# A change to a kernel

A Trainium2 kernel in raw Bass. Each change is traced through the code before it is run; then its result is given, and at the end why.

## The inputs

From the reference program:

~~~python
kernel_name = 'mk_gnn_preln_d4_gnn_r8_73d48a'
~~~

The reference program's inputs, by name, type and shape:

~~~text
x: float32 [6250, 64]
src: int32 [200000]
dst: int32 [200000]
edge_attr_64: float32 [200000, 64]
edge_weight: float32 [200000]
L0_gnn_W1: float32 [64, 64]
L0_gnn_b1: float32 [64]
L0_gnn_W2: float32 [64, 64]
L0_gnn_b2: float32 [64]
L0_gnn_G1: float32 [64, 64]
L0_gnn_g1: float32 [64]
L0_gnn_G2: float32 [64, 64]
L0_gnn_g2: float32 [64]
L1_gnn_W: float32 [64, 64]
L1_gnn_b: float32 [64]
L2_gnn_W: float32 [64, 64]
L2_gnn_b: float32 [64]
L3_gnn_Wl0: float32 [64, 64]
L3_gnn_bl0: float32 [64]
L3_gnn_Wr0: float32 [64, 64]
L3_gnn_Wl1: float32 [64, 64]
L3_gnn_bl1: float32 [64]
L3_gnn_Wr1: float32 [64, 64]
~~~

## The kernel

This version passes the check below. Parts that the changes do not touch are left out, as marked.

~~~python
import concourse.bass as bass
from concourse import mybir
from contextlib import ExitStack
P = 128
N_NODES, N_EDGES, D = 6250, 200000, 64
NW = -(-N_NODES // P)
NWP = NW + NW % 2
NODES = NW * P
DUMMY = NODES - 1
CH = 512
R = 8
EDGES = -(-N_EDGES // (R * P)) * R * P
TILES = EDGES // P
CHUNKS = EDGES // CH
QT = CH // P
CSTEPS = CHUNKS + NW - 1
# ... lines 17 to 22 stand in the diff
EPS = 1e-5
def ds(start, size):
    return bass.DynSlice(start, size)
def wait(eng, sem, value):
    if not isinstance(value, int) or value > 0:
        eng.wait_ge(sem, value)
def gnn_kernel(nc, x, edge_t, dst_tiles, src_tiles, src_rows, dst_rows, w_rows, w1g1, w2g2, b1g1, b2g2,
               w_gcn, w_l2, w_l0, w_r0, w_l1, w_r1, b_gcn, b_l2, b_l0, b_l1, out):
    f32, bf16, i32 = mybir.dt.float32, mybir.dt.bfloat16, mybir.dt.int32
    ALU, ACT, AX = mybir.AluOpType, mybir.ActivationFunctionType, mybir.AxisListType
    ctx = ExitStack()
    with ctx:
        def sb(name, shape, dt=f32):
            return ctx.enter_context(nc.sbuf_tensor(name, shape, dt))
        def sem(name):
# ... lines 38 to 48 stand in the diff
        scale1 = sb("scale1", [P, NWP])
        scale2 = sb("scale2", [P, NWP])
        scale3 = sb("scale3", [P, NWP])
        mean = sb("mean", [P, NWP])
        rstd = sb("rstd", [P, NWP])
        iota = sb("iota", [P, TSTEPS])
        dkey_c = sb("dkey_c", [P, CSTEPS * QT])
        dkey = sb("dkey", [P, TSTEPS])
# ... lines 57 to 67 stand in the diff
        drow_i = s1v[:, TILES:2 * TILES].bitcast(i32)
        wrow = s2v[:, 0:TILES]
        mask = s2v[:, TILES:2 * TILES]
        run = skey[:, 0:TILES]
        pos = accv[:, 0:TILES]
# ... lines 73 to 75 left out
        ident = sb("ident", [P, P])
        before = sb("before", [P, P])
        ones = sb("ones", [P, P])
        wcol = sb("wcol", [P, NW])
        wfirst = sb("wfirst", [P, NW])
        pidx = sb("pidx", [P, 1])
# ... lines 82 to 91 stand in the diff
        w2s = sb("w2s", [P, P])
        b1s = sb("b1s", [P, 1])
        b2s = H[:, 0:CH // D, :].rearrange("p a b -> p (a b)")
        b2t = H[:, CH // D:2 * CH // D, :].rearrange("p a b -> p (a b)")
        b2u = H[:, 2 * CH // D:3 * CH // D, :].rearrange("p a b -> p (a b)")
        b2b = sb("b2b", [P, CH], bf16)
        onesb = sb("onesb", [P, P], bf16)
# ... lines 99 to 119 stand in the diff
        s_v = sem("s_v")
        s_cnt, s_tot, s_wst, s_wind, s_wsum, s_win = (sem(n) for n in ("s_cnt", "s_tot", "s_wst", "s_wind", "s_wsum", "s_win"))
        s_slot, s_stg, s_sc = sem("s_slot"), sem("s_stg"), [sem(f"s_sc{i}") for i in range(2)]
        s_xc = [sem(f"s_xc{i}") for i in range(R0)]
        s_mm1, s_h1, s_mm2, s_sl, s_msg, s_oh0, s_scat, s_acc = (sem(n) for n in (
            "s_mm1", "s_h1", "s_mm2", "s_sl", "s_msg", "s_oh0", "s_scat", "s_acc"))
        s_dp, s_do, s_dm = sem("s_dp"), sem("s_do"), sem("s_dm")
        s_rec = sem("s_rec")
        s_idx, s_g = ([sem(f"{n}{i}") for i in range(2)] for n in ("s_idx", "s_g"))
# ... lines 129 to 134 stand in the diff
        s_tab, s_tst, s_fin, s_out = sem("s_tab"), sem("s_tst"), sem("s_fin"), sem("s_out")
        block = ctx.enter_context(nc.Block())
        N_WEIGHTS = 4 + 6 + 4
        PASSES = 4
        GROUPS = [list(range(g, min(g + 4, NWP // 2))) for g in range(0, NWP // 2, 4)]
        LINEARS = [1, 1, 2, 2]
        def load(eng, ap, top):
            _, values = nc.values_load_multi_w_load_instructions(
                ap, engines=[eng.engine], min_val=0, max_val=top,
                skip_runtime_bounds_check_because="counts of windows that have begun, the first of which always has, and steps at which they begin")
            return values
        def windows(eng, tab, s, n):
            return load(eng, tab[0:1, ds(s, n)], NW - 1)
        def less(a, b, top):
            return nc.s_assert_within(a - b, 0, top, skip_runtime_bounds_check_because="each step goes to a window or to a tile, and window w begins w steps or more after the first")
        @block.sync
        def _(sp):
# ... lines 152 to 163 left out
            def chunk(s, u, w):
                c = less(s, w, CHUNKS - 1)
                wait(sp, s_mm1, s - R0 + 1)
                sp.dma_start(xs[:, u, :], edge_t[ds(c, 1), :, :].rearrange("a p e -> (a p) e")).then_inc(s_xc[u], 16)
            for s, w in enumerate(windows(sp, dwin_c, 0, R0)):
                chunk(s, s, w)
            with sp.Fori(1, CSTEPS // R0, 1) as i:
                for u, w in enumerate(windows(sp, dwin_c, i * R0, R0)):
                    chunk(i * R0 + u, u, w)
            for p in range(2):
# ... lines 174 to 183 stand in the diff
                    sp.dma_start(idx_s[:, p, :], rows[:, ds((i * 2 + p) * R, R)]).then_inc(s_idx[p], 16)
                for p in range(2):
                    stage(0, p)
# ... lines 187 to 192 stand in the diff
            sp.dma_start(out[full * P:N_NODES, :], X[0:N_NODES - full * P, full, :]).then_inc(s_out, 16)
            sp.wait_ge(s_out, 32)
        @block.gpsimd
        def _(pool):
# ... lines 197 to 227 left out
            def gather(k, i, p):
                pool.wait_ge(s_idx[p], (i + (k * (TURNS // 2) + 1)) * 16)
                pool.sem_inc(s_begun, 1)
# ... lines 231 to 237 stand in the diff
                with pool.Fori(1, TURNS // 2, 1) as i:
                    for p in range(2):
                        gather(k, i, p)
        @block.scalar
        def _(act):
# ... lines 243 to 268 left out
            def linear(k):
                for g, pairs in enumerate(GROUPS):
                    for o in range(LINEARS[k]):
                        at_n[0] += 1
# ... lines 273 to 296 stand in the diff
                    if k < 2:
                        act.wait_ge(s_var, 3 + 2 * k)
                        sc = scale1 if k == 0 else scale2
# ... lines 300 to 312 stand in the diff
        def _(pe):
            pe.wait_ge(s_const, 6)
# ... lines 315 to 323 stand in the diff
                for j in range(0, steps, 512):
                    m = min(512, steps - j)
                    last = nc.tensor.matmul(ps[0:1, 4 + j // 512, 0:m], ones[0:NW, 0:1], s2v[0:NW, TILES + j:TILES + j + m],
                                            start=True, stop=True)
                last.then_inc(s_wsum, 1)
# ... lines 329 to 331 left out
            def up(s, u):
                wait(pe, s_h1, s - 1)
                pe.wait_ge(s_xc[u], 16 * (s // R0 + 1) if isinstance(s, int) else (s - u) * (16 // R0) + 16)
                for h in range(2):
                    last = nc.tensor.matmul(ps[:, 2 * (u % 2) + h, 0:CH // 2], w1s[:, h, :],
# ... lines 337 to 369 left out
            def degree(i, p, first, last):
                pe.wait_ge(s_do, i * 2 + (p + 1))
                for u in range(R):
                    ins = nc.tensor.matmul(ps[:, 7, 0:NW], ohd[:, u, :], ohw[:, u, :], start=first and u == 0,
                                           stop=last and u == R - 1, skip_group_check=True)
                ins.then_inc(s_dm, 1)
            at_n, ev_n = [0], [0]
            def linear(k):
# ... lines 378 to 389 left out
                for g in range(len(GROUPS)):
# ... lines 391 to 396 left out
                    for j in range(len(GROUPS[g])):
                        for o in range(n_op):
                            last = nc.tensor.matmul(ps[:, 4 + g % 2, j * P:(j + 1) * P], at[:, g % 2, o, j * P:(j + 1) * P],
                                                    wns[ws[o]][:, :], start=o == 0, stop=o == n_op - 1)
                    last.then_inc(s_y, 1)
                ev_n[0] += len(GROUPS)
            def add_up(k, i, p):
                pe.wait_ge(s_oh, i * 2 + (k * TURNS + p + 1))
                pe.wait_ge(s_g[p], i * (16 * R) + 16 * R * (k * (TURNS // 2) + 1))
                for u in range(R):
# ... lines 407 to 429 stand in the diff
            def link(ins):
                chain[0] += 1
                ins.then_inc(s_v, 1)
                dve.wait_ge(s_v, chain[0])
# ... lines 434 to 474 left out
            V.scalar_tensor_tensor(out=slot_i[:, :], in0=slot_i[:, :], scalar=float(TILES), in1=srow_i,
                                   op0=ALU.mult, op1=ALU.add).then_inc(s_slot, 1)
            dve.wait_ge(s_slot, 1)
            link(V.tensor_single_scalar(tmp_i, drow_i, 7, op=ALU.logical_shift_right))
# ... lines 479 to 484 stand in the diff
                link(V.tensor_copy(wst[:, 0:1], wst_i[:, 1:2]))
                link(V.tensor_scalar(wst[:, 1:2], wst[:, 0:1], float(last), pidx[0:NW, :], ALU.min, ALU.add))
                steps = CSTEPS if n == 0 else TSTEPS
# ... lines 488 to 494 stand in the diff
                    ins = V.tensor_single_scalar(tab[:, j:j + m], ps[0:1, 4 + j // 512, 0:m], -1.0, op=ALU.add)
                ins.then_inc(s_win, 1)
                dve.wait_ge(s_win, n + 1)
            def relay(w, n, q, steps, key):
                s = load(dve, wbeg[n][0:1, ds(w, 1)], steps // q - 1)[0]
                t = less(s, w, TILES // q - 1)
                to, of = s1v[:, ds(s * q, TILES)], s2v[:, ds(t * q, TILES)]
                if key:
                    ins = V.tensor_scalar(to, of, wfirst[:, ds(w, 1)], None, ALU.add)
                else:
                    ins = V.tensor_copy(to, of)
                ins.then_inc(s_lay2, 1)
# ... lines 507 to 595 left out
            def degree(i, p):
                t = i * 2 + p
                wait(dve, s_dm, t)
                wide = lambda v, n: v.rearrange("p (r a) -> p r a", a=1).broadcast_to([P, R, n])
                V.tensor_tensor(ohd, iota_q.broadcast_to([P, R, P]), wide(lo_f[:, ds(t * R, R)], P), ALU.is_equal)
                V.tensor_tensor(ohw[:, :, :], wcol[:, :].rearrange("p (a n) -> p a n", a=1).broadcast_to([P, R, NW]),
                                wide(hi_f[:, ds(t * R, R)], NW), ALU.is_equal).then_inc(s_dp, 1)
                dve.wait_ge(s_dp, t + 1)
                V.tensor_tensor(ohw[:, :, :], ohw[:, :, :], wide(wgt[:, ds(t * R, R)], NW), ALU.mult).then_inc(s_do, 1)
# ... lines 605 to 622 left out
            def degrees(sc, deg):
# ... lines 624 to 627 left out
                V.tensor_scalar(sc[:, :], sc[:, :], 1.0, None, ALU.add).then_inc(s_var, 1)
                var_n[0] += 1
                dve.wait_ge(s_std, var_n[0])
# ... lines 631 to 636 stand in the diff
                def onehot(i, p):
                    t = i * 2 + p
                    wait(dve, s_mm, k * TURNS + i * 2 + p - 1)
                    wide = lambda v: v.rearrange("p (r a) -> p r a", a=1).broadcast_to([P, R, P])
                    ins = V.tensor_tensor(oh[:, p, :, :], iota_q.broadcast_to([P, R, P]), wide(key[:, ds(t * R, R)]),
                                          ALU.is_equal)
                    if k == 1:
                        ins.then_inc(s_wt, 1)
                        dve.wait_ge(s_wt, t + 1)
                        ins = V.tensor_tensor(oh[:, p, :, :], oh[:, p, :, :], wide(swgt[:, ds(t * R, R)]), ALU.mult)
                    ins.then_inc(s_oh, 1)
                def add(i, p):
                    t = i * 2 + p
                    turn = i * 2 + (k * TURNS + p + 1)
                    if not isinstance(i, int):
                        turn = dve.snap(turn)
                    w = windows(dve, tab, t * R, R)
                    dve.wait_ge(s_mm, turn)
                    for u in range(R):
                        wait(dve, s_add[u - 1], turn if u else turn - 1)
                        to = ACC[:, ds(w[u], 1), 0:D].rearrange("p a b -> p (a b)")
                        V.tensor_tensor(to, to, ps[:, 2 * p + u // 4, D * (u % 4):D * (u % 4 + 1)], ALU.add).then_inc(s_add[u], 1)
# ... lines 659 to 680 stand in the diff
            degrees(scale1, scale3[:, :])
            V.memset(scale3[:, 0:1], 0.0).then_inc(s_op, 1)
# ... lines 683 to 690 stand in the diff
                                        op0=ALU.max, op1=ALU.add))
            layernorm()
            dve.wait_ge(s_dm, DEGREE_TURNS)
# ... lines 694 to 697 left out
            V.tensor_copy(ACC[:, :, 0:D], S1[:, :, :]).then_inc(s_tab, 1)
            spread(1)
            V.tensor_tensor(S1[:, :, :], ACC[:, :, 0:D], bc(scale2), ALU.mult).then_inc(s_op, 1)
            dve.wait_ge(s_op, 2)
            link(V.tensor_tensor(X[:, :, :], X[:, :, :], bias(bns[1], NWP), ALU.add))
            products(lambda ww, nw, y: V.tensor_tensor(X[:, ww, :], X[:, ww, :], y, ALU.add))
# ... lines 704 to 719 stand in the diff
def kernel(**inputs):
    import numpy as np
# ... lines 722 to 768 left out
~~~

## The check

Each version is built for the chip and then run in the instruction-level simulator with its race detector on. The run must end, and the outputs must be finite and agree with the reference within bounds. A version can fail by a data race, a semaphore race, a deadlock, NaN or inf, wrong values, a read of memory that it has not written, or a refusal by the build. The simulator fills memory that was never written with NaN and refuses most reads of bytes that still belong to an earlier tile.

## Change 1, to the kernel above

~~~diff
--- before.py
+++ after.py
@@ -17,6 +17,15 @@
 TSTEPS = TILES + NW - 1
 R0 = 4
 TURNS = TSTEPS // R
+BLOCKS = NW * NW
+BSTEPS = TILES + BLOCKS - 1
+G = 4
+UNITS = BSTEPS // G
+UNITS0 = TILES // R // 2 * 4
+ROWS = BSTEPS // P
+SPAN = 512
+TCH = -(-TILES // P)
+OVER = 65536 // NW + 1
 DEGREE_TURNS = TILES // R
 WIDE = 3328
 MW = D + 1
@@ -38,11 +47,13 @@
             return ctx.enter_context(nc.semaphore(name))
         records = nc.dram_tensor("records", (EDGES, 4), i32).ap()
         table = nc.dram_tensor("table", (NODES, D), f32).ap()
+        dense = nc.dram_tensor("dense", ((NW + 2) * P * NW, P), f32).ap()
+        places = nc.dram_tensor("places", (1, BSTEPS), i32).ap()
         X = sb("X", [P, NWP, D])
         H = sb("H", [P, NWP, D])
         ACC = sb("ACC", [P, NWP, MW])
-        s1v = sb("S1", [P, WIDE])
-        s2v = sb("S2", [P, WIDE])
+        s12 = sb("s12", [P, 2 * WIDE])
+        s1v, s2v = s12[:, 0:WIDE], s12[:, WIDE:2 * WIDE]
         S1 = s1v[:, 0:NWP * D].rearrange("p (a b) -> p a b", b=D)
         S2 = s2v[:, 0:NWP * D].rearrange("p (a b) -> p a b", b=D)
         count = sb("count", [P, NWP])
@@ -57,11 +68,12 @@
         dget = sb("dget", [P, TSTEPS], i32)
         rec = sb("rec", [P, TILES, 4], i32)
         recf = rec[:, :, :].bitcast(f32)
-        skey = sb("skey", [P, TSTEPS])
-        sget = sb("sget", [P, TSTEPS], i32)
-        swgt = sb("swgt", [P, TSTEPS])
-        hi_f = sb("hi_f", [P, TILES])
-        lo_f = sb("lo_f", [P, TILES])
+        laid = sb("laid", [P, 3 * TSTEPS])
+        skey = laid[:, 0:TSTEPS]
+        sget = laid[:, TSTEPS:2 * TSTEPS].bitcast(i32)
+        swgt = laid[:, 2 * TSTEPS:3 * TSTEPS]
+        hilo = sb("hilo", [P, 2 * TILES])
+        hi_f, lo_f = hilo[:, 0:TILES], hilo[:, TILES:2 * TILES]
         slot_i = sb("slot_i", [P, TILES], i32)
         accv = ACC[:, :, :].rearrange("p a b -> p (a b)")
         srow_i = s1v[:, 0:TILES].bitcast(i32)
@@ -82,10 +94,14 @@
         cnt = sb("cnt", [P, 2, NW])
         cex = sb("cex", [P, 2, NW])
         base = sb("base", [P, NW])
+        mark = sb("mark", [32, P])
+        block_at = sb("block_at", [32, P])
+        parts = sb("parts", [P, ROWS // 4 * 4 + TCH])
         wst_i = sb("wst_i", [NW, 4], i32)
         wst = sb("wst", [NW, 4])
-        wbeg = [sb(f"wbeg{i}", [1, NW], i32) for i in range(3)]
+        wbeg = [sb(f"wbeg{i}", [1, NW], i32) for i in range(2)]
         dwin_c = sb("dwin_c", [1, CSTEPS], i32)
+        place_s = dwin_c[:, 0:6 * G]
         dwin_t = sb("dwin_t", [1, TSTEPS], i32)
         swin_t = sb("swin_t", [1, TSTEPS], i32)
         w1s = sb("w1s", [P, 2, P])
@@ -99,21 +115,39 @@
         part = sb("part", [P, 3])
         wns = [sb(f"wn{i}", [P, P]) for i in range(6)]
         bns = [sb(f"bn{i}", [P, D]) for i in range(4)]
-        ring = sb("ring", [P, R0 * CH])
+        ring = sb("ring", [P, (UNITS - UNITS0) * G])
         xs = ring[:, 0:2 * CH].rearrange("p (r e) -> p r e", r=R0)
         h1 = ring[:, 2 * CH:4 * CH].rearrange("p (r e) -> p r e", r=2)
-        at = ring[:, :].rearrange("p (a b e) -> p a b e", a=2, b=2)
+        at = ring[:, 0:4 * CH].rearrange("p (a b e) -> p a b e", a=2, b=2)
         mlp = sb("mlp", [P, 2 * QT * (2 * D + MW)])
         quarters = lambda at, n: mlp[:, at * 2 * QT:(at + n) * 2 * QT].rearrange("p (a q d) -> p a q d", a=2, q=QT)
         sl, th, msg = quarters(0, D), quarters(D, D), quarters(2 * D, MW)
         ohd = mlp[:, 0:R * P].rearrange("p (r n) -> p r n", r=R)
+        bone_iota = mlp[:, R * P:R * P + G * P].bitcast(bf16).rearrange("p (n j) -> p n j", j=2 * G)
         wgt = dkey_c[:, 0:TILES]
         idx_s = sb("idx_s", [P, 2, R], i32)
         rec_s = sb("rec_s", [P, 2, R, 4], i32)
         got = sb("got", [P, 2, R, D])
         oh = sb("oh", [P, 2, R, P])
         oh0 = oh[:, 0, :, :].rearrange("p (a q) n -> p a q n", q=QT)
+        hone = oh[:, 1, :, :].rearrange("p a b -> p (a b)")[:, 0:2 * R * NW].bitcast(bf16).rearrange(
+            "p (r k u n) -> p r k u n", r=2, k=2, u=R)
+        bhi = s12[0:NW, 2 * WIDE - NW * 16:2 * WIDE].bitcast(bf16).rearrange("p (w n) -> p w n", w=NW)
+        blo = s12[0:NW, 2 * WIDE - NW * 80:2 * WIDE - NW * 16].bitcast(bf16).rearrange("p (w n) -> p w n", w=NW)
         ohw = sb("ohw", [P, R, NW])
+        flat = recf.rearrange("p t k -> p (t k)")
+        same = flat[:, 0:BSTEPS + 1]
+        sums = flat[:, BSTEPS + 1:BSTEPS + 1 + 2 * G * P].rearrange("p (r j n) -> p r j n", r=2, j=G)
+        bone = flat[:, BSTEPS + 1 + 2 * G * P:BSTEPS + 1 + 4 * G * P].bitcast(bf16).rearrange(
+            "p (r n j) -> p r n j", r=2, j=2 * G)
+        bkey = [slot_i[:, :].bitcast(bf16).rearrange("p (u j) -> p u j", j=2 * G),
+                ring[:, :].bitcast(bf16).rearrange("p (u j) -> p u j", j=2 * G)]
+        tt = s12[:, 0:3 * TCH * P].rearrange("p (k c e) -> p k c e", k=3, c=TCH)
+        sel = s12[:, 3 * TCH * P:3 * TCH * P + 2 * SPAN].rearrange("p (r n) -> p r n", r=2)
+        tmp = [H[:, SPAN // D * i:SPAN // D * (i + 1), :].rearrange("p a b -> p (a b)") for i in range(6)]
+        HALF = NW // 2 + 1
+        strips = [(flat[:, 0:HALF * P], flat[:, HALF * P:NW * P]),
+                  (laid[:, 0:HALF * P], hilo[:, 0:(NW - HALF) * P])]
         ps = ctx.enter_context(nc.psum_tensor("ps", [P, 8, 512], f32))
         s_w, s_x, s_dt, s_st, s_rows = sem("s_w"), sem("s_x"), sem("s_dt"), sem("s_st"), sem("s_rows")
         s_const, s_pc = sem("s_const"), sem("s_pc")
@@ -129,6 +163,12 @@
         s_oh, s_mm, s_add = sem("s_oh"), sem("s_mm"), [sem(f"s_add{i}") for i in range(R)]
         s_wt = sem("s_wt")
         s_key, s_lay, s_lay2, s_kept = sem("s_key"), sem("s_lay"), sem("s_lay2"), sem("s_kept")
+        s_hp, s_hm, s_bh, s_bhm, s_pre, s_prem = (sem(n) for n in ("s_hp", "s_hm", "s_bh", "s_bhm", "s_pre", "s_prem"))
+        s_cast, s_tr, s_te, s_ex, s_exm, s_sel, s_selm = (sem(n) for n in (
+            "s_cast", "s_tr", "s_te", "s_ex", "s_exm", "s_sel", "s_selm"))
+        s_pl, s_pld, s_pls = sem("s_pl"), sem("s_pld"), sem("s_pls")
+        s_bo, s_bm, s_bs, s_bw = sem("s_bo"), sem("s_bm"), sem("s_bs"), [sem(f"s_bw{i}") for i in range(2)]
+        s_strip, s_pd, s_pe = [sem(f"s_strip{i}") for i in range(2)], sem("s_pd"), sem("s_pe")
         s_begun, s_placed = sem("s_begun"), sem("s_placed")
         s_var, s_std = sem("s_var"), sem("s_std")
         s_op, s_tp, s_at, s_y, s_ev = sem("s_op"), sem("s_tp"), sem("s_at"), sem("s_y"), sem("s_ev")
@@ -174,10 +214,9 @@
                 sp.wait_ge(s_sc[p], 16 * R * (TILES // R // 2))
             sp.wait_ge(s_kept, 1)
             sp.dma_start(rec[:, :, :], records.rearrange("(p t) k -> p t k", p=P)).then_inc(s_rec, 16)
-            for k in range(PASSES):
+            for k in range(2):
                 sp.wait_ge(s_tab, k + 1)
-                of = [S1, S1, H, H][k]
-                sp.dma_start(table.rearrange("(w p) f -> p w f", p=P), of[:, 0:NW, :]).then_inc(s_tst, 16)
+                sp.dma_start(table.rearrange("(w p) f -> p w f", p=P), S1[:, 0:NW, :]).then_inc(s_tst, 16)
                 rows = sget if k == 1 else dget
                 def stage(i, p):
                     wait(sp, s_mm, k * TURNS + i * 2 + p - 1)
@@ -187,6 +226,22 @@
                 with sp.Fori(1, TURNS // 2, 1) as i:
                     for p in range(2):
                         stage(i, p)
+            for r in range(2):
+                sp.wait_ge(s_bw[r], 16 * G * (UNITS // 2))
+            sp.wait_ge(s_tab, 3)
+            def strip(kk, w, r):
+                if kk or not isinstance(w, int) or w > 1:
+                    sp.wait_ge(s_pd, w + (NW * kk - 1))
+                rows = dense[ds(w * (P * NW), P * NW), :].rearrange("(p s) n -> p (s n)", p=P)
+                sp.dma_start(strips[r][0], rows[:, 0:HALF * P]).then_inc(s_strip[r], 16)
+                sp.dma_start(strips[r][1], rows[:, HALF * P:NW * P]).then_inc(s_strip[r], 16)
+            for kk in range(2):
+                strip(kk, 0, 0)
+                strip(kk, 1, 1)
+                strip(kk, 2, 0)
+                with sp.Fori(1, NW // 2, 1) as i:
+                    strip(kk, i * 2 + 1, 1)
+                    strip(kk, i * 2 + 2, 0)
             sp.wait_ge(s_fin, 1)
             full = N_NODES // P
             sp.dma_start(out[0:full * P, :].rearrange("(w p) f -> p w f", p=P), X[:, 0:full, :]).then_inc(s_out, 16)
@@ -231,7 +286,7 @@
                 for u in range(R):
                     pool.indirect_dma_start(got[:, p, u, :], None, table,
                                             bass.IndirectOffsetOnAxis(ap=idx_s[:, p, u:u + 1], axis=0)).then_inc(s_g[p], 16)
-            for k in range(PASSES):
+            for k in range(2):
                 pool.wait_ge(s_tst, 16 * (k + 1))
                 for p in range(2):
                     gather(k, 0, p)
@@ -273,24 +328,18 @@
                         act.wait_ge(s_tp, at_n[0])
                         n = len(pairs) * P
                         nc.scalar.activation(at[:, g % 2, o, 0:n], ps[:, 2 * (g % 2) + o, 0:n], ACT.Copy).then_inc(s_at, 1)
-            lay_n = [0]
-            def relay(to, of, key):
-                def linked(ins):
-                    lay_n[0] += 1
-                    ins.then_inc(s_lay, 1)
-                    act.wait_ge(s_lay, lay_n[0])
-                linked(nc.scalar.activation(s2v[:, 0:TILES], of, ACT.Copy))
-                with act.Fori(0, NW, 1) as w:
-                    s = load(act, wbeg[2][0:1, ds(w, 1)], TSTEPS - 1)[0]
-                    src_at = s2v[:, ds(less(s, w, TILES - 1), TILES)]
-                    if key:
-                        ins = nc.scalar.activation(s1v[:, ds(s, TILES)], src_at, ACT.Identity, bias=wfirst[:, ds(w, 1)])
-                    else:
-                        ins = nc.scalar.activation(s1v[:, ds(s, TILES)], src_at, ACT.Copy)
-                    ins.then_inc(s_lay, 1)
-                    act.wait_ge(s_lay, w + (lay_n[0] + 1))
-                lay_n[0] += NW
-                linked(nc.scalar.activation(to, s1v[:, 0:TSTEPS], ACT.Copy))
+            def write(n, q):
+                slot = n % 2 if isinstance(n, int) else (q // G + 1) % 2
+                at_rows = load(act, place_s[0:1, q:q + G], (NW + 1) * P * NW - 1)
+                act.wait_ge(s_bs, n * G + G)
+                for j in range(G):
+                    act.dma_start(dense[ds(at_rows[j], P * NW), :].rearrange("(p s) n -> p (s n)", p=P)[:, 0:P],
+                                  sums[:, slot, j, :]).then_inc(s_bw[slot], 16)
+            def writes(n, count, m):
+                act.dma_start(place_s[0:1, 0:count * G], places[0:1, ds(n * G - G, count * G)]).then_inc(s_pls, 16)
+                act.wait_ge(s_pls, m * 16 + 16)
+                for v in range(count):
+                    write(n - 1 + v, v * G)
             for k in range(PASSES):
                 if k < 3:
                     std(2 + 2 * k if k < 2 else 6)
@@ -300,13 +349,25 @@
                         nc.scalar.activation(sc[:, :], sc[:, :], ACT.Sqrt).then_inc(s_std, 1)
                 if k == 0:
                     linear(0)
-                    act.wait_ge(s_rec, 16)
-                    act.wait_ge(s_tst, 16)
-                    act.wait_ge(s_tab, 1)
-                    flat = lambda v: v.rearrange("p t a -> p (t a)")
-                    relay(skey[:, :], flat(rec[:, :, 0:1]), True)
-                    relay(sget[:, :], flat(rec[:, :, 1:2]), False)
-                    relay(swgt[:, :], flat(recf[:, :, 2:3]), False)
+                    for g in range(0, BSTEPS, SPAN):
+                        act.wait_ge(s_pl, g // SPAN + 1)
+                        m = min(SPAN, BSTEPS - g)
+                        act.dma_start(places[0:1, g:g + m], tmp[4 + g // SPAN % 2][0:1, 0:m].bitcast(i32)).then_inc(s_pld, 16)
+                    act.wait_ge(s_pld, 16 * -(-BSTEPS // SPAN))
+                    act.dma_start(place_s[0:1, G:4 * G], places[0:1, 0:3 * G]).then_inc(s_pls, 16)
+                    act.wait_ge(s_pls, 16)
+                    for v in range(3):
+                        write(v, (v + 1) * G)
+                    with act.Fori(1, DEGREE_TURNS // 2, 1) as i:
+                        writes(i * 4, 4, i)
+                elif k == 1:
+                    with act.Fori(1, TURNS // 2, 1) as i:
+                        writes(i * 6 + (UNITS0 - 6), 6, i + (DEGREE_TURNS // 2 - 1))
+                    last = DEGREE_TURNS // 2 + TURNS // 2 - 1
+                    act.dma_start(place_s[0:1, 0:G], places[0:1, BSTEPS - G:BSTEPS]).then_inc(s_pls, 16)
+                    act.wait_ge(s_pls, last * 16 + 16)
+                    write(UNITS - 1, 0)
+                    linear(k)
                 else:
                     linear(k)
         @block.tensor
@@ -315,9 +376,26 @@
             pe.wait_ge(s_cnt, 1)
             nc.tensor.matmul(ps[:, 0, 0:NW], before[:, :], cnt[:, 0, :], start=True, stop=False)
             nc.tensor.matmul(ps[:, 0, 0:NW], ones[:, :], cex[:, 0, :], start=False, stop=True).then_inc(s_tot, 1)
+            def blocks(i, p, first, last):
+                pe.wait_ge(s_hp, i * 2 + (p + 1))
+                for u in range(R):
+                    ins = nc.tensor.matmul(ps[0:NW, 3, 0:NW], hone[:, p, 0, u, :], hone[:, p, 1, u, :], start=first and u == 0,
+                                           stop=last and u == R - 1, skip_group_check=True)
+                ins.then_inc(s_hm, 1)
             pe.wait_ge(s_cnt, 2)
             nc.tensor.matmul(ps[0:NW, 1, 0:1], cex[:, 0, :], ones[:, 0:1], start=True, stop=True)
             nc.tensor.matmul(ps[0:NW, 2, 0:1], cex[:, 1, :], ones[:, 0:1], start=True, stop=True).then_inc(s_tot, 1)
+            blocks(0, 0, True, False)
+            blocks(0, 1, False, False)
+            with pe.Fori(1, TILES // R // 2, 1) as i:
+                blocks(i, 0, False, False)
+                blocks(i, 1, False, True)
+            pe.wait_ge(s_bh, 1)
+            for w in range(NW):
+                ins = nc.tensor.matmul(ps[0:32, 0, 0:P], bhi[:, w, :], blo[:, w, :], start=w == 0, stop=w == NW - 1)
+            ins.then_inc(s_bhm, 1)
+            pe.wait_ge(s_pre, 1)
+            nc.tensor.matmul(ps[0:32, 0, P:P + 1], before[0:32, 0:32], part[0:32, 0:1], start=True, stop=True).then_inc(s_prem, 1)
             for n, steps in enumerate((CSTEPS, TSTEPS, TSTEPS)):
                 pe.wait_ge(s_wind, n + 1)
                 nc.tensor.matmul(ps[0:1, 3, 0:NW], wst[:, 1:2], ident[0:NW, 0:NW], start=True, stop=True)
@@ -407,23 +485,86 @@
                     ins = nc.tensor.matmul(ps[:, 2 * p + u // 4, D * (u % 4):D * (u % 4 + 1)], oh[:, p, u, :], got[:, p, u, :],
                                            start=True, stop=True)
                 ins.then_inc(s_mm, 1)
-            for k in range(PASSES):
-                if k == 0:
-                    linear(0)
+            def layout():
+                pe.wait_ge(s_cast, 1)
+                for k in range(3):
+                    if k == 2:
+                        pe.wait_ge(s_te, 1)
+                    for c in range(TCH):
+                        m = min(P, TILES - c * P)
+                        last = nc.tensor.transpose(ps[0:m, 4 * (k % 2) + c // 4, c % 4 * P:c % 4 * P + P],
+                                                   recf[:, c * P:c * P + m, k], ident[:, :])
+                    last.then_inc(s_tr, 1)
+                pe.wait_ge(s_te, 3)
+                pe.wait_ge(s_ex, 1)
+                for j in range(0, BSTEPS, 512):
+                    m = min(512, BSTEPS - j)
+                    last = nc.tensor.matmul(ps[:, j // 512, 0:m], ones[0:32, :], same[0:32, j:j + m], start=True, stop=True)
+                last.then_inc(s_exm, 1)
+                n_ex, n_sel = 1, 0
+                for steps, keys in ((BSTEPS, 2), (TSTEPS, 3)):
+                    for g in range(0, steps, SPAN):
+                        m = min(SPAN, steps - g)
+                        n_ex += 1
+                        pe.wait_ge(s_ex, n_ex)
+                        rows = 32 if keys == 2 else NW
+                        nc.tensor.matmul(ps[:, 6, 0:m], ones[0:rows, :], tmp[3][0:rows, 0:m], start=True, stop=True).then_inc(s_exm, 1)
+                        for c in range(TCH):
+                            n_sel += 1
+                            pe.wait_ge(s_sel, n_sel)
+                            r = min(P, TILES - c * P)
+                            for k in range(keys):
+                                last = nc.tensor.matmul(ps[:, k, 0:m], tt[0:r, k, c, :], sel[0:r, c % 2, 0:m],
+                                                        start=c == 0, stop=c == TCH - 1, skip_group_check=True)
+                            last.then_inc(s_selm, 1)
+            def unit(n, v):
+                pe.wait_ge(s_bo, n + 1)
+                wait(pe, s_bs, n * G - G)
+                for j in range(G):
+                    ins = nc.tensor.matmul(ps[:, 4 + v % 2, j * P:(j + 1) * P], bone[:, v % 2, :, j], bone[:, v % 2, :, G + j],
+                                           start=True, stop=True)
+                ins.then_inc(s_bm, 1)
+            linear(0)
+            layout()
+            for p in range(2):
+                add_up(0, 0, p)
+                unit(2 * p, 0)
+                unit(2 * p + 1, 1)
+                degree(0, p, p == 0, False)
+            with pe.Fori(1, DEGREE_TURNS // 2, 1) as i:
                 for p in range(2):
-                    add_up(k, 0, p)
-                    if k == 0:
-                        degree(0, p, p == 0, False)
-                if k == 0:
-                    with pe.Fori(1, DEGREE_TURNS // 2, 1) as i:
-                        for p in range(2):
-                            add_up(k, i, p)
-                            degree(i, p, False, p == 1)
-                with pe.Fori(DEGREE_TURNS // 2 if k == 0 else 1, TURNS // 2, 1) as i:
-                    for p in range(2):
-                        add_up(k, i, p)
-                if k:
-                    linear(k)
+                    add_up(0, i, p)
+                    unit(i * 4 + 2 * p, 0)
+                    unit(i * 4 + 2 * p + 1, 1)
+                    degree(i, p, False, p == 1)
+            with pe.Fori(DEGREE_TURNS // 2, TURNS // 2, 1) as i:
+                for p in range(2):
+                    add_up(0, i, p)
+            for p in range(2):
+                add_up(1, 0, p)
+            with pe.Fori(1, TURNS // 2, 1) as i:
+                for p in range(2):
+                    add_up(1, i, p)
+                    for v in range(3):
+                        unit(i * 6 + (UNITS0 - 6 + 3 * p + v), p + v)
+            linear(1)
+            def strip(kk, w, r, m):
+                pe.wait_ge(s_strip[r], m * 32 + 32 * (kk * (NW // 2 + 1 - r) + 1))
+                wait(pe, s_pe, w + (NW * kk - 1))
+                for v in range(NW):
+                    of = strips[r][v // HALF]
+                    v0 = v % HALF * P
+                    ins = nc.tensor.matmul(ps[:, 6 + r, 0:D], of[:, v0:v0 + P], H[:, v, :], start=v == 0, stop=v == NW - 1)
+                ins.then_inc(s_pd, 1)
+            for kk in range(2):
+                pe.wait_ge(s_tab, 3 + kk)
+                strip(kk, 0, 0, 0)
+                strip(kk, 1, 1, 0)
+                strip(kk, 2, 0, 1)
+                with pe.Fori(1, NW // 2, 1) as i:
+                    strip(kk, i * 2 + 1, 1, i)
+                    strip(kk, i * 2 + 2, 0, i + 1)
+                linear(2 + kk)
         @block.vector
         def _(dve):
             chain = [0]
@@ -479,6 +620,51 @@
             link(V.tensor_copy(pos, tmp_i))
             tally(pos)
             dve.wait_ge(s_tot, 2)
+            wide3 = lambda v: v.rearrange("p (r a) -> p r a", a=1).broadcast_to([P, R, NW])
+            wcol_r = wcol[:, :].rearrange("p (a n) -> p a n", a=1).broadcast_to([P, R, NW])
+            def blocks(i, p):
+                t = i * 2 + p
+                wait(dve, s_hm, t - 1)
+                V.tensor_tensor(hone[:, p, 0, :, :], wcol_r, wide3(hi_f[:, ds(t * R, R)]), ALU.is_equal)
+                V.tensor_tensor(hone[:, p, 1, :, :], wcol_r, wide3(pos[:, ds(t * R, R)]), ALU.is_equal).then_inc(s_hp, 1)
+            blocks(0, 0)
+            blocks(0, 1)
+            with dve.Fori(1, TILES // R // 2, 1) as i:
+                blocks(i, 0)
+                blocks(i, 1)
+            dve.wait_ge(s_hm, TILES // R)
+            link(V.tensor_copy(cex[0:NW, 0, :], ps[0:NW, 3, 0:NW]))
+            link(V.memset(cex[0:NW, 1, 0:1], 0.0))
+            link(V.tensor_tensor_scan(cex[0:NW, 1, 1:NW], ones[0:NW, 0:NW - 1], cex[0:NW, 0, 0:NW - 1], 0.0, ALU.mult, ALU.add))
+            link(V.tensor_copy(wst[:, 0:1], ps[0:NW, 1, 0:1]))
+            bt_i = base[0:NW, :].bitcast(i32)
+            link(V.tensor_scalar(bt_i, cex[0:NW, 1, :], wst[:, 0:1], None, ALU.add))
+            link(V.tensor_single_scalar(bt_i, bt_i, 7, op=ALU.logical_shift_right))
+            link(V.tensor_copy(cex[0:NW, 0, :], bt_i))
+            link(V.tensor_scalar(cex[0:NW, 0, :], cex[0:NW, 0, :], float(TILES - 1), None, ALU.min))
+            link(V.tensor_scalar(cex[0:NW, 1, :], wcol[0:NW, :], 1.0, None, ALU.mult))
+            link(V.tensor_scalar(part[0:NW, 0:1], pidx[0:NW, :], float(NW), None, ALU.mult))
+            link(V.tensor_scalar(cex[0:NW, 1, :], cex[0:NW, 1, :], part[0:NW, 0:1], None, ALU.add))
+            link(V.tensor_tensor(bt_i, cex[0:NW, 0, :], cex[0:NW, 1, :], ALU.add))
+            step_i = wfirst[0:NW, :].bitcast(i32)
+            link(V.tensor_single_scalar(step_i, bt_i, P - 1, op=ALU.bitwise_and))
+            link(V.tensor_copy(cex[0:NW, 0, :], step_i))
+            link(V.tensor_single_scalar(step_i, bt_i, 7, op=ALU.logical_shift_right))
+            link(V.tensor_copy(cex[0:NW, 1, :], step_i))
+            V.tensor_tensor(blo, iota[0:NW, 0:P].rearrange("p (a n) -> p a n", a=1).broadcast_to([NW, NW, P]),
+                            cex[0:NW, 0, :].rearrange("p (r a) -> p r a", a=1).broadcast_to([NW, NW, P]), ALU.is_equal)
+            V.tensor_tensor(bhi, iota[0:NW, 0:32].rearrange("p (a n) -> p a n", a=1).broadcast_to([NW, NW, 32]),
+                            cex[0:NW, 1, :].rearrange("p (r a) -> p r a", a=1).broadcast_to([NW, NW, 32]),
+                            ALU.is_equal).then_inc(s_bh, 1)
+            dve.wait_ge(s_bhm, 1)
+            link(V.tensor_copy(mark[:, :], ps[0:32, 0, 0:P]))
+            link(V.tensor_tensor_scan(block_at[:, :], ones[0:32, :], mark[:, :], 0.0, ALU.mult, ALU.add))
+            V.tensor_copy(part[0:32, 0:1], block_at[:, P - 1:P]).then_inc(s_pre, 1)
+            dve.wait_ge(s_prem, 1)
+            link(V.tensor_copy(part[0:32, 1:2], ps[0:32, 0, P:P + 1]))
+            link(V.tensor_scalar(block_at[:, :], block_at[:, :], part[0:32, 1:2], -1.0, ALU.add, ALU.add))
+            for j in range(ROWS // 4 * 4 + TCH):
+                V.tensor_scalar(parts[:, j:j + 1], pidx[:, :], float(P * (j - ROWS // 4 * 4)), None, ALU.add)
             for n, (bank, shift, last) in enumerate(((2, 9, CHUNKS - 1), (2, 7, TILES - 1), (1, 7, TILES - 1))):
                 link(V.tensor_copy(wst_i[:, 0:1], ps[0:NW, bank, 0:1]))
                 link(V.tensor_single_scalar(wst_i[:, 1:2], wst_i[:, 0:1], shift, op=ALU.logical_shift_right))
@@ -488,7 +674,8 @@
                 V.tensor_scalar(s2v[0:NW, TILES:TILES + steps], iota[0:NW, 0:steps], wst[:, 1:2], None,
                                 ALU.is_ge).then_inc(s_wind, 1)
                 dve.wait_ge(s_wsum, n + 1)
-                V.tensor_copy(wbeg[n][:, :], ps[0:1, 3, 0:NW])
+                if n < 2:
+                    V.tensor_copy(wbeg[n][:, :], ps[0:1, 3, 0:NW])
                 tab = (dwin_c, dwin_t, swin_t)[n]
                 for j in range(0, steps, 512):
                     m = min(512, steps - j)
@@ -631,6 +818,112 @@
                 link(V.reciprocal(sc[:, :], sc[:, :]))
                 link(V.tensor_tensor(sc[:, :], sc[:, :], mean[:, :], ALU.mult))
             bias = lambda b, nw: b[:, :].rearrange("p (a d) -> p a d", a=1).broadcast_to([P, nw, D])
+            def layout():
+                dve.wait_ge(s_rec, 16)
+                for k in range(2):
+                    ins = V.tensor_copy(recf[:, :, k:k + 1], rec[:, :, k:k + 1])
+                ins.then_inc(s_cast, 1)
+                dve.wait_ge(s_tst, 16)
+                for k in range(3):
+                    dve.wait_ge(s_tr, k + 1)
+                    b, full = 4 * (k % 2), TCH // 4 * 4
+                    V.tensor_copy(tt[:, k, 0:full, :].rearrange("p c e -> p (c e)"),
+                                  ps[:, b:b + TCH // 4, :].rearrange("p a b -> p (a b)"))
+                    m = TILES - full * P
+                    V.tensor_copy(tt[0:m, k, full, :], ps[0:m, b + TCH // 4, 0:P]).then_inc(s_te, 1)
+                dve.wait_ge(s_te, 3)
+                def spanned(rows, table, h, n):
+                    return (rows.rearrange("p (h n) -> p h n", n=P), table[:, :].rearrange("p (a n) -> p a n", a=1).broadcast_to([32, n, P]),
+                            ident[0:32, h:h + n].rearrange("p (h a) -> p h a", a=1).broadcast_to([32, n, P]), ALU.mult)
+                V.tensor_tensor(*spanned(same[0:32, 0:BSTEPS], mark, 0, ROWS)).then_inc(s_ex, 1)
+                dve.wait_ge(s_exm, 1)
+                link(V.memset(same[:, BSTEPS:BSTEPS + 1], 0.0))
+                for j in range(0, BSTEPS, 512):
+                    m = min(512, BSTEPS - j)
+                    ins = V.tensor_scalar(same[:, j:j + m], ps[:, j // 512, 0:m], -1.0, 1.0, ALU.mult, ALU.add)
+                link(ins)
+                n_ex, n_sel = 1, 0
+                t_tile, t_a, t_b, t_rows = tmp[0:4]
+                a_i, b_i = t_a.bitcast(i32), t_b.bitcast(i32)
+                for steps, keys in ((BSTEPS, 2), (TSTEPS, 3)):
+                    for g in range(0, steps, SPAN):
+                        m = min(SPAN, steps - g)
+                        n_ex += 1
+                        e = ps[:, 6, 0:m]
+                        if keys == 2:
+                            V.tensor_tensor(*spanned(t_rows[0:32, 0:m], block_at, g // P, m // P)).then_inc(s_ex, 1)
+                            dve.wait_ge(s_exm, n_ex)
+                            link(V.scalar_tensor_tensor(out=t_tile[:, 0:m], in0=e, scalar=-1.0, in1=iota[:, 0:m],
+                                                        op0=ALU.mult, op1=ALU.add))
+                            col = ROWS // 4 * 4 - g // P
+                        else:
+                            V.tensor_scalar(t_rows[0:NW, 0:m], iota[0:NW, g:g + m], wst[:, 1:2], None, ALU.is_ge).then_inc(s_ex, 1)
+                            dve.wait_ge(s_exm, n_ex)
+                            link(V.tensor_scalar(t_a[:, 0:m], e, -1.0, None, ALU.add))
+                            link(V.scalar_tensor_tensor(out=t_tile[:, 0:m], in0=t_a[:, 0:m], scalar=-1.0, in1=iota[:, g:g + m],
+                                                        op0=ALU.mult, op1=ALU.add))
+                            col = ROWS // 4 * 4
+                        for c in range(TCH):
+                            wait(dve, s_selm, n_sel - 1)
+                            n_sel += 1
+                            V.tensor_scalar(sel[:, c % 2, 0:m], t_tile[:, 0:m], parts[:, col + c:col + c + 1], None,
+                                            ALU.is_equal).then_inc(s_sel, 1)
+                        if keys == 2:
+                            link(V.tensor_copy(a_i[:, 0:m], e))
+                            link(V.tensor_single_scalar(a_i[:, 0:m], a_i[:, 0:m], OVER, op=ALU.mult))
+                            link(V.tensor_single_scalar(a_i[:, 0:m], a_i[:, 0:m], 16, op=ALU.logical_shift_right))
+                            link(V.tensor_copy(t_b[:, 0:m], a_i[:, 0:m]))
+                            link(V.scalar_tensor_tensor(out=t_a[:, 0:m], in0=t_b[:, 0:m], scalar=-float(NW), in1=e,
+                                                        op0=ALU.mult, op1=ALU.add))
+                            dve.wait_ge(s_selm, n_sel)
+                            for k, window in ((0, t_b), (1, t_a)):
+                                u = 0
+                                while u < m // G:
+                                    u0 = g // G + u
+                                    tab = int(u0 >= UNITS0)
+                                    n = min(m // G - u, (UNITS if tab else UNITS0) - u0)
+                                    to = bkey[tab][:, u0 - tab * UNITS0:u0 - tab * UNITS0 + n, G * k:G * k + G]
+                                    by = lambda v: v[:, u * G:(u + n) * G].rearrange("p (u j) -> p u j", j=G)
+                                    ins = V.scalar_tensor_tensor(out=to, in0=by(window), scalar=-float(P), in1=by(ps[:, k, :]),
+                                                                 op0=ALU.mult, op1=ALU.add)
+                                    u += n
+                            link(ins)
+                            place = tmp[4 + g // SPAN % 2]
+                            link(V.tensor_scalar(t_a[:, 0:m], t_a[:, 0:m], -float(NW), float(P * NW), ALU.add, ALU.mult))
+                            link(V.tensor_tensor(t_rows[:, 0:m], same[:, g + 1:g + 1 + m], t_a[:, 0:m], ALU.mult))
+                            link(V.tensor_tensor(t_a[:, 0:m], t_a[:, 0:m], t_rows[:, 0:m], ALU.subtract))
+                            wait(dve, s_pld, 16 * (g // SPAN - 1))
+                            V.scalar_tensor_tensor(out=place[:, 0:m].bitcast(i32), in0=t_a[:, 0:m], scalar=float(NW * P * NW),
+                                                   in1=t_b[:, 0:m], op0=ALU.add, op1=ALU.add).then_inc(s_pl, 1)
+                            dve.wait_ge(s_pl, g // SPAN + 1)
+                        else:
+                            link(V.tensor_scalar(t_a[:, 0:m], t_a[:, 0:m], -float(P), None, ALU.mult))
+                            dve.wait_ge(s_selm, n_sel)
+                            V.tensor_tensor(skey[:, g:g + m], ps[:, 0, 0:m], t_a[:, 0:m], ALU.add)
+                            V.tensor_copy(sget[:, g:g + m], ps[:, 1, 0:m])
+                            link(V.tensor_copy(swgt[:, g:g + m], ps[:, 2, 0:m]))
+                V.tensor_copy(bone_iota, iota[:, 0:P].rearrange("p (n a) -> p n a", a=1).broadcast_to([P, P, 2 * G]))
+                link(V.memset(sums[:, 1, G - 1:G, :], 0.0))
+            def unit_ones(n, v, tab):
+                wait(dve, s_bm, n - 1)
+                V.tensor_tensor(bone[:, v % 2, :, :], bone_iota,
+                                bkey[tab][:, ds(n - tab * UNITS0, 1), :].broadcast_to([P, P, 2 * G]),
+                                ALU.is_equal).then_inc(s_bo, 1)
+            def unit_add(n, v):
+                dve.wait_ge(s_bm, n + 1)
+                if isinstance(n, int):
+                    wait(dve, s_bw[v % 2], n // 2 * (16 * G))
+                else:
+                    dve.wait_ge(s_bw[v % 2], (n - (v % 2)) * (8 * G))
+                for j in range(G):
+                    wait(dve, s_bs, n * G + j)
+                    prev = sums[:, v % 2, j - 1, :] if j else sums[:, (v + 1) % 2, G - 1, :]
+                    V.scalar_tensor_tensor(out=sums[:, v % 2, j, :], in0=prev, scalar=same[:, ds(n * G + j, 1)],
+                                           in1=ps[:, 4 + v % 2, j * P:(j + 1) * P], op0=ALU.mult, op1=ALU.add).then_inc(s_bs, 1)
+            def unit(n, v, tab):
+                unit_ones(n, v, tab)
+                if not isinstance(n, int) or n:
+                    unit_add(n - 1, v + 1)
             def spread(k):
                 tab = swin_t if k == 1 else dwin_t
                 key = skey if k == 1 else dkey
@@ -659,22 +952,45 @@
                 onehot(0, 0)
                 onehot(0, 1)
                 if k == 0:
+                    unit(0, 0, 0)
                     degree(0, 0)
+                    unit(1, 1, 0)
                 add(0, 0)
                 if k == 0:
+                    unit(2, 0, 0)
+                    unit(3, 1, 0)
                     degree(0, 1)
                     with dve.Fori(1, DEGREE_TURNS // 2, 1) as i:
+                        n = i * 4
+                        onehot(i, 0)
+                        unit(n, 0, 0)
+                        add(i - 1, 1)
+                        unit(n + 1, 1, 0)
+                        degree(i, 0)
+                        onehot(i, 1)
+                        unit(n + 2, 0, 0)
+                        add(i, 0)
+                        unit(n + 3, 1, 0)
+                        degree(i, 1)
+                    with dve.Fori(DEGREE_TURNS // 2, TURNS // 2, 1) as i:
                         onehot(i, 0)
                         add(i - 1, 1)
-                        degree(i, 0)
                         onehot(i, 1)
                         add(i, 0)
-                        degree(i, 1)
-                with dve.Fori(DEGREE_TURNS // 2 if k == 0 else 1, TURNS // 2, 1) as i:
-                    onehot(i, 0)
-                    add(i - 1, 1)
-                    onehot(i, 1)
-                    add(i, 0)
+                else:
+                    with dve.Fori(1, TURNS // 2, 1) as i:
+                        n = i * 6 + (UNITS0 - 6)
+                        onehot(i, 0)
+                        unit(n, 0, 1)
+                        add(i - 1, 1)
+                        unit(n + 1, 1, 1)
+                        unit(n + 2, 0, 1)
+                        onehot(i, 1)
+                        unit(n + 3, 1, 1)
+                        add(i, 0)
+                        unit(n + 4, 0, 1)
+                        unit(n + 5, 1, 1)
+                    unit_add(UNITS - 1, UNITS - 1)
                 add(TURNS // 2 - 1, 1)
                 dve.wait_ge(s_add[R - 1], (k + 1) * TURNS)
             link(V.tensor_scalar(scale3[:, :], count[:, :], 1.0, None, ALU.add))
@@ -683,8 +999,8 @@
             sc1 = lambda ww, nw: scale1[:, ww].rearrange("p (w a) -> p w a", a=1).broadcast_to([P, nw, D])
             products(lambda ww, nw, y: V.tensor_tensor(S1[:, ww, :], y, sc1(ww, nw), ALU.mult))
             V.tensor_copy(ACC[:, :, 0:D], S1[:, :, :]).then_inc(s_tab, 1)
+            layout()
             spread(0)
-            dve.wait_ge(s_lay, 3 * (NW + 2))
             link(V.tensor_tensor(S1[:, :, :], ACC[:, :, 0:D], bc(scale1), ALU.mult))
             link(V.tensor_tensor(S1[:, :, :], S1[:, :, :], bias(bns[0], NWP), ALU.add))
             link(V.scalar_tensor_tensor(out=X[:, :, :], in0=S1[:, :, :], scalar=0.0, in1=X[:, :, :],
@@ -704,16 +1020,24 @@
             layernorm()
             link(V.tensor_scalar(scale3[:, :], count[:, :], 1.0, None, ALU.max))
             link(V.reciprocal(scale3[:, :], scale3[:, :]))
-            V.memset(ACC[:, :, :], 0.0).then_inc(s_tab, 1)
+            V.memset(S1[:, NW:NWP, :], 0.0).then_inc(s_tab, 1)
             dve.wait_ge(s_tab, 3)
-            spread(2)
-            V.tensor_tensor(S1[:, :, :], ACC[:, :, 0:D], bc(scale3), ALU.mult).then_inc(s_op, 1)
+            def means(kk):
+                def window(w, r):
+                    dve.wait_ge(s_pd, w + (NW * kk + 1))
+                    V.tensor_scalar(S1[:, ds(w, 1), :].rearrange("p a b -> p (a b)"), ps[:, 6 + r, 0:D], scale3[:, ds(w, 1)],
+                                    None, ALU.mult).then_inc(s_pe, 1)
+                window(0, 0)
+                with dve.Fori(0, NW // 2, 1) as i:
+                    window(i * 2 + 1, 1)
+                    window(i * 2 + 2, 0)
+                dve.wait_ge(s_pe, NW * (kk + 1))
+                V.memset(mean[:, 0:1], 0.0).then_inc(s_op, 1)
+            means(0)
             products(lambda ww, nw, y: V.tensor_tensor(S2[:, ww, :], y, bias(bns[2], nw), ALU.add))
             link(V.tensor_scalar(H[:, :, :], S2[:, :, :], 0.0, None, ALU.max))
-            V.memset(ACC[:, :, :], 0.0).then_inc(s_tab, 1)
-            dve.wait_ge(s_tab, 4)
-            spread(3)
-            V.tensor_tensor(S1[:, :, :], ACC[:, :, 0:D], bc(scale3), ALU.mult).then_inc(s_op, 1)
+            V.memset(mean[:, 0:1], 0.0).then_inc(s_tab, 1)
+            means(1)
             link(V.tensor_tensor(X[:, :, :], X[:, :, :], bias(bns[3], NWP), ALU.add))
             products(lambda ww, nw, y: V.tensor_tensor(X[:, ww, :], X[:, ww, :], y, ALU.add))
             V.memset(mean[:, 0:1], 0.0).then_inc(s_fin, 1)
~~~

### Trace

1. Hunks in order.
 - Constants: BLOCKS, BSTEPS, G, UNITS, UNITS0, ROWS, TCH, OVER.
 - DRAM `dense`, `places`; `s12` merges S1/S2.
 - `laid` and `hilo` merge skey/sget/swgt and hi_f/lo_f.
 - New `mark`, `block_at`, `parts`; two `wbeg`; `place_s` over `dwin_c`.
 - `ring` resized; views hone, bhi, blo, same, sums, bone, bkey, tt, sel, tmp, strips.
 - New semaphores s_hp to s_pe.
 - Sync: two table passes, then `strip` loads. Pool: two gather passes.
 - Scalar: `relay` removed, `write`/`writes` added.
 - Tensor: `blocks`, prefix, `layout`, `unit`, `strip`; banks 0 to 7.
 - Vector: block counts, `layout`, `unit_ones`/`unit_add`, `means`; the s_lay wait removed.

2. Constants. NW=49, NWP=50, TILES=1568, TSTEPS=1616, TURNS=202, BLOCKS=2401, BSTEPS=3968, UNITS=992, UNITS0=392, ROWS=31, TCH=13, DEGREE_TURNS=196. Pass 0 makes 4 + 97·4 = 392 units and pass 1 makes 100·6 = 600, in total 992.

3. Space, bytes per partition. X+H+ACC 38600; s12 26624; count, scales, mean, rstd 1200; iota 6464; dkey_c 7040; dkey+dget 12928; rec 25088; laid 19392; hilo 12544; slot_i 6272: 156152. The printed smaller ones: ident/before/ones 1536, wcol/wfirst/pidx 396, cnt/cex/base 980, mark/block_at/parts 1188, wst 32, wbeg 392, dwin tables 14688, w1s/w2s/b1s 1540, b2b/onesb 1280, part/wns/bns 4108, ring 9600, mlp 6176, idx_s/rec_s/got/oh 12608, ohw 1568: 56092. Sum 212244 against about 212,800 (about 208 KiB). It fits by about 600 bytes before padding; lines 73-75 are left out, so this supports no refusal by itself.

4. View bounds. tt 3·13·128=4992 plus sel 1024 is 6016 of 6656. same 3969, sums to 4993, bone to 6017 of 6272. bkey[0] is 3136 bf16 = 392·8; bkey[1] is 4800 = 600·8. bone_iota ends at 1536 of 1544. Strips need 3200 and 3072 in flat (6272), 3200 in laid (4848), 3072 in hilo (3136). All fit.

5. Is `blocks` sound? Vector waits s_hm ≥ t−1 before rewriting half p = t%2, so turn t−2's matmuls are complete. Only the first matmul in bank 3 has start. The Trainium skill's PSUM page says the others then accumulate where written bits are set; the 49×49 output is constant, so the sums hold. Closed.

6. Is data overwritten early in `layout`? Transposes of recf follow s_cast; `same` overwrites rec only after `dve.wait_ge(s_te, 3)`, which follows all three transposes. tt overwrites S1 only after `dve.wait_ge(s_tst, 16)`, and the values remain in ACC. bkey[1] over `at` is written after s_tr, which the tensor queue reaches after linear(0). Closed.

7. Unit pipeline. Tensor waits s_bs ≥ 4n−4, so unit n−2's bank is drained. Vector reuses slot n%2 after s_bw ≥ 64·(n//2), the completion of every earlier write of that slot. n=0 reads sums[:,1,3], memset to zero. Scalar: units 0..2, then i=97 gives 387..390; pass 1 i=1 gives 391..396, i=100 gives 985..990, then 991. s_pls ends at 199·16, and `last * 16 + 16` with last=198 agrees. No deadlock here.

8. Places. The last step of a block gets dst·6272+src; any other gets 49·6272+src, a spare area. `dense[ds(at_rows[j], P * NW), :]` then writes rows at+49p. Can two writes hit the same rows unordered? Within one unit the four dma_start calls have no wait between them, and neighbouring units use separate s_bw counts. There are 3968−2401 = 1567 non-final steps, and up to 49 consecutive blocks share one src. Two non-final steps of the same src in one unit therefore write identical spare rows. The DMA page of the Trainium skill says DMAs are not ordered without a wait on the first one's completion semaphore, even through one engine. The spare data is never read, so values survive, but these are unordered DRAM writes, with the data deciding where they occur.

9. Strip loads. `strip(kk, w, r)` alternates r: w=0,2,...,48 use r=0 and 1,3,...,47 use r=1. NW is odd. For kk=0, w=2 waits s_pd ≥ 1 (strip 0 consumed); w=25 waits 24 (strip 23 consumed); w=48 waits 47 (strip 46 consumed). Each covers the previous user of its buffer.

10. Turn of kk: for kk=1, w=0, r=0 the line `sp.wait_ge(s_pd, w + (NW * kk - 1))` waits for 48. s_pd=48 means strips 0..47 are consumed. The previous user of strips[0] is w=48 of kk=0, the 49th; its matmuls end with s_pd=49. Does another wait cover it? Sync waits s_tab 3 only once, before both rounds, and the kk loop holds no s_strip or s_tab wait. Tensor's `pe.wait_ge(s_tab, 3 + kk)` holds tensor, not sync. Nothing closes it.

11. Consequence: the two DMAs of kk=1, w=0 overwrite `flat` while tensor still has strip 48's 49 matmuls to run from it. They can also overlap strip 48's own load, since sync never waits for that load. The bytes differ (dst window 0 against 48), so this is a read/write conflict, with a possible write/write one. The increments of s_strip[0] also mix: tensor's wait for 800 could count the next load's 16s. That is a secondary semaphore race on the same buffer.

12. The same formula in tensor for s_pe: kk=1, w=0 waits 48, though bank 6's last drain is the 49th. There `s_tab` ≥ 4 comes after `dve.wait_ge(s_pe, NW * (kk + 1))`, so it closes. The sync queue has no such guard. w=1 of kk=1 waits 49, and buffer 1's last user was strip 47, so it is safe.

13. `means`: window w waits s_pd ≥ w+1+49kk, and the s_strip targets 32·25 and 32·24 per round match the counts. These are consistent.

14. Weighing. Units, layout and space close. The spare-area writes of step 8 are met earlier, where the data brings two of them together. The strip reuse of steps 10 and 11 is unordered on every schedule: the wait is one short because 49 is odd. Both are data races, with the semaphore mixing behind them. The forecast is a data race.

Verdict before the run: it fails with a data race (chance of passing: 5 in 100).

### Result

The version failed with a semaphore race.

~~~text
SemaphoreRace: DVE (I-4679) waits for semaphore $167 s_pld >= 16, which can be met by Activation (I-857) (incremented it to 16) and also by Activation (I-859) (incremented it to 32): on hardware the wait may pass after either.
~~~

## Trying a fix

DVE's `wait(dve, s_pld, 16 * (g // SPAN - 1))` asks for 16 at span 2, before it rewrites `tmp[4]`. Activation's stores of spans 0 and 1 likely are I-857 and I-859. Both can be in flight on one count, so span 1 can supply part of the 16 while span 0 still reads `tmp[4]`. The added shared `s_pld` set this off. Each slot needs its own count, since span 2's increment already follows DVE's wait. Two printed neighbours also lack ordering. At `kk` 1, sync reloads `strips[0]` at `s_pd` 48, though strip 48 ends at 49. Non-final steps of one source window write the same spare rows of `dense`. Units n and n+1 can overlap, so eight spare places are needed; unit n+2 follows `s_bw` of unit n.

~~~diff
--- before.py
+++ after.py
@@ -167,5 +167,5 @@
         s_cast, s_tr, s_te, s_ex, s_exm, s_sel, s_selm = (sem(n) for n in (
             "s_cast", "s_tr", "s_te", "s_ex", "s_exm", "s_sel", "s_selm"))
-        s_pl, s_pld, s_pls = sem("s_pl"), sem("s_pld"), sem("s_pls")
+        s_pl, s_pld, s_pls = sem("s_pl"), [sem(f"s_pld{i}") for i in range(2)], sem("s_pls")
         s_bo, s_bm, s_bs, s_bw = sem("s_bo"), sem("s_bm"), sem("s_bs"), [sem(f"s_bw{i}") for i in range(2)]
         s_strip, s_pd, s_pe = [sem(f"s_strip{i}") for i in range(2)], sem("s_pd"), sem("s_pe")
@@ -237,4 +237,5 @@
                 sp.dma_start(strips[r][1], rows[:, HALF * P:NW * P]).then_inc(s_strip[r], 16)
             for kk in range(2):
+                wait(sp, s_pd, NW * kk)
                 strip(kk, 0, 0)
                 strip(kk, 1, 1)
@@ -353,6 +354,8 @@
                         act.wait_ge(s_pl, g // SPAN + 1)
                         m = min(SPAN, BSTEPS - g)
-                        act.dma_start(places[0:1, g:g + m], tmp[4 + g // SPAN % 2][0:1, 0:m].bitcast(i32)).then_inc(s_pld, 16)
-                    act.wait_ge(s_pld, 16 * -(-BSTEPS // SPAN))
+                        act.dma_start(places[0:1, g:g + m], tmp[4 + g // SPAN % 2][0:1, 0:m].bitcast(i32)).then_inc(
+                            s_pld[g // SPAN % 2], 16)
+                    for p in range(2):
+                        act.wait_ge(s_pld[p], 16 * ((-(-BSTEPS // SPAN) + 1 - p) // 2))
                     act.dma_start(place_s[0:1, G:4 * G], places[0:1, 0:3 * G]).then_inc(s_pls, 16)
                     act.wait_ge(s_pls, 16)
@@ -890,10 +893,14 @@
                             link(ins)
                             place = tmp[4 + g // SPAN % 2]
+                            spare = iota[:, 0:2 * G].rearrange("p (a j) -> p a j", a=1).broadcast_to([P, m // (2 * G), 2 * G])
+                            eights = lambda v: v.rearrange("p (q j) -> p q j", j=2 * G)
                             link(V.tensor_scalar(t_a[:, 0:m], t_a[:, 0:m], -float(NW), float(P * NW), ALU.add, ALU.mult))
+                            link(V.tensor_tensor(t_a[:, 0:m], t_a[:, 0:m], t_b[:, 0:m], ALU.add))
+                            link(V.tensor_tensor(eights(t_a[:, 0:m]), eights(t_a[:, 0:m]), spare, ALU.subtract))
                             link(V.tensor_tensor(t_rows[:, 0:m], same[:, g + 1:g + 1 + m], t_a[:, 0:m], ALU.mult))
                             link(V.tensor_tensor(t_a[:, 0:m], t_a[:, 0:m], t_rows[:, 0:m], ALU.subtract))
-                            wait(dve, s_pld, 16 * (g // SPAN - 1))
-                            V.scalar_tensor_tensor(out=place[:, 0:m].bitcast(i32), in0=t_a[:, 0:m], scalar=float(NW * P * NW),
-                                                   in1=t_b[:, 0:m], op0=ALU.add, op1=ALU.add).then_inc(s_pl, 1)
+                            wait(dve, s_pld[g // SPAN % 2], 16 * (g // SPAN // 2))
+                            V.scalar_tensor_tensor(out=eights(place[:, 0:m].bitcast(i32)), in0=eights(t_a[:, 0:m]),
+                                                   scalar=float(NW * P * NW), in1=spare, op0=ALU.add, op1=ALU.add).then_inc(s_pl, 1)
                             dve.wait_ge(s_pl, g // SPAN + 1)
                         else:
~~~

Each `s_pld` semaphore now has at most one uncounted store before DVE's wait, and each ends at 64 after four spans. Sync waits for 49 before the second round. A final step keeps its place, and a non-final one gets 49·6272 plus its step modulo 8, within bounds. The patch adds one semaphore and no SBUF. Risks are the three-dimensional views and faults after the early stop, such as an overlay read by a left-out line. They weigh moderately. Chance of passing: 62 in 100.

The patched version passed the check.

The run confirms that the patched version ends clean in the check; it was not run on a chip. The patch cures the reported fault with a count per slot, keeping two stores in flight. It gives up only the unordered start of round two's first strip load, and each span gains two vector operations. The strip wait and the spare rows were not tested alone, so the runs do not show that the check needs either hunk; the case for each rests on the printed code.

## Why change 1 failed

The deciding rule is on the Trainium skill's DMA page: a threshold on a semaphore shared by DMAs in flight, if it is below their full total, does not name which has landed. Nothing protected these lines before the change, because the staging of `places` is new with it.

By that page a chip could be harmed: `tmp[4]` may be overwritten under chunk 0's read, corrupting `places`. Not run.

The trace in hindsight. Step 6 asked what `layout` overwrites early but stopped at rec, S1 and the ring; step 7 counted s_bw and s_pls. No step visited `wait(dve, s_pld, 16 * (g // SPAN - 1))`, yet step 14 says layout closes. Running three chunks against scalar's issue loop would have shown two DMAs outstanding on one counter.

Step 14 then forecast a data race from the strip reuse and the spare-area writes, though both come after this wait in layout.

Steps 10 and 11 still describe a real gap in the code. The patched version closes it with `wait(sp, s_pd, NW * kk)`, which gives 49 before the second round. Step 8's clashing spare rows are also gone there: steps of neighbouring units take disjoint rows. The failing run reported neither.

To carry over. When a change adds a double-buffered DMA staging loop, list for each wait every DMA on that semaphore that the wait does not count and that is ordered neither after the wait nor after the increments it counts. If such a DMA can supply any part of the count, the wait does not protect the earlier buffer.
